# A change to a kernel

A Trainium2 kernel in Tile for eight cores. Each change is traced through the code before it is run; then its result is given, and at the end why.

## The inputs

From the reference program:

~~~python
kernel_name = 'mk_flamingo_gated_d1_seqx_r2_db0393'
~~~

The reference program's inputs, by name, type and shape, before any split over the cores:

~~~text
x: bfloat16 [16, 256, 512]
ctx_1024: bfloat16 [16, 256, 512]
g_xattn: bfloat16 [1]
g_ffn: bfloat16 [1]
L0_xattn_igate_w: bfloat16 [8, 1536]
L0_xattn_igate_b: bfloat16 [8]
L0_xattn_fgate_w: bfloat16 [8, 1536]
L0_xattn_fgate_b: bfloat16 [8]
L0_xattn_ln_scale: bfloat16 [512]
L0_ffn_router_w: bfloat16 [16, 512]
L0_ffn_expert_gate: bfloat16 [16, 512, 256]
L0_ffn_expert_up: bfloat16 [16, 512, 256]
L0_ffn_expert_down: bfloat16 [16, 256, 512]
L0_ffn_shared_gate: bfloat16 [512, 512]
L0_ffn_shared_up: bfloat16 [512, 512]
L0_ffn_shared_down: bfloat16 [512, 512]
~~~

## The kernel

This version passes the check below.

~~~python
from concourse import mybir
import concourse.bass as bass
from concourse.libnrt import PhysicalAddress, get_dma_mask_from_physical, logical_to_physical_core_id
F32 = mybir.dt.float32
F32R = mybir.dt.float32r
BF = mybir.dt.bfloat16
U32 = mybir.dt.uint32
ALU = mybir.AluOpType
ACTF = mybir.ActivationFunctionType
P = 128
D = 512
NH = 8
DH = 64
E = 16
CAP = 56
SP64 = 64
SL = E * CAP
HS = SL // 2
def input_shard_spec():
    c = ("core_a", "core_b", "hbm")
    return {"x": (c, None, None), "ctx_1024": (c, None, None)}
def kernel(tc, ins, outs):
    nc = tc.nc
    V, S, G, T, SP = nc.vector, nc.scalar, nc.gpsimd, nc.tensor, nc.sync
    out = outs[0]
    ins = {k: v[tuple(slice(None) for _ in v.shape)] for k, v in ins.items()}
    from contextlib import ExitStack
    with ExitStack() as st:
        cp = st.enter_context(tc.sbuf_pool(name="const", bufs=1))
        wp = st.enter_context(tc.sbuf_pool(name="wts", bufs=1))
        pp = st.enter_context(tc.sbuf_pool(name="pers", bufs=1))
        k2 = st.enter_context(tc.sbuf_pool(name="work2", bufs=2))
        wr = st.enter_context(tc.sbuf_pool(name="wrot", bufs=6))
        t3 = st.enter_context(tc.sbuf_pool(name="t3", bufs=6))
        dmp = st.enter_context(tc.sbuf_pool(name="dmp", bufs=5))
        k3 = st.enter_context(tc.sbuf_pool(name="work3", bufs=4))
        k1 = st.enter_context(tc.sbuf_pool(name="work1", bufs=1))
        k4 = st.enter_context(tc.sbuf_pool(name="work4", bufs=2))
        psA = st.enter_context(tc.psum_pool(name="psA", bufs=2))
        psO = st.enter_context(tc.psum_pool(name="psO", bufs=1))
        blk = tc.block(schedule_with_timeline_sim=True)
        blk.__enter__()
        S.preload_act_table_set("natural_log_exp_and_others")
        def bank(tag, dt=F32):
            n = 512 if dt != BF else 1024
            return psA.tile([P, n], dt, name=tag, tag=tag)
        xs = [pp.tile([P, 2, D], BF, name=f"x{b}") for b in range(2)]
        cs_ = [k2.tile([P, 2, D], BF, name=f"c{b}", tag="cm") for b in range(2)]
        graw = [dmp.tile([16, 768], BF, name="graw", tag="Dm") for _ in range(2)]
        rraw = dmp.tile([16, D], BF, name="rraw", tag="Dm")
        gbias = cp.tile([P, 16], BF, name="gbias")
        gg = cp.tile([P, 2], BF, name="gg")
        lnsc = dmp.tile([P, D], BF, name="lnsc", tag="Dm")
        SP.dma_start(out=xs[0][:], in_=ins["x"][0].rearrange("(n p) d -> p n d", p=P))
        S.dma_start(out=cs_[0][:], in_=ins["ctx_1024"][0].rearrange("(n p) d -> p n d", p=P))
        for n in range(2):
            S.dma_start(out=graw[n][0:8, :], in_=ins["L0_xattn_igate_w"][:, n * 768:(n + 1) * 768])
            SP.dma_start(out=graw[n][8:16, :], in_=ins["L0_xattn_fgate_w"][:, n * 768:(n + 1) * 768])
        SP.dma_start(out=xs[1][:], in_=ins["x"][1].rearrange("(n p) d -> p n d", p=P))
        SP.dma_start(out=cs_[1][:], in_=ins["ctx_1024"][1].rearrange("(n p) d -> p n d", p=P))
        SP.dma_start(out=gbias[:, 0:8], in_=ins["L0_xattn_igate_b"].unsqueeze(0).broadcast_to([P, 8]))
        SP.dma_start(out=gbias[:, 8:16], in_=ins["L0_xattn_fgate_b"].unsqueeze(0).broadcast_to([P, 8]))
        SP.dma_start(out=rraw[:], in_=ins["L0_ffn_router_w"])
        SP.dma_start(out=lnsc[:], in_=ins["L0_xattn_ln_scale"].unsqueeze(0).broadcast_to([P, D]))
        SP.dma_start(out=gg[:, 0:1], in_=ins["g_xattn"].unsqueeze(0).broadcast_to([P, 1]))
        SP.dma_start(out=gg[:, 1:2], in_=ins["g_ffn"].unsqueeze(0).broadcast_to([P, 1]))
        wsg = wp.tile([P, 4, D], BF, name="wsg")
        wsu = wp.tile([P, 4, D], BF, name="wsu")
        wsd = wp.tile([P, 4, D], BF, name="wsd")
        SP.dma_start(out=wsg[:], in_=ins["L0_ffn_shared_gate"].rearrange("(k p) i -> p k i", p=P))
        SP.dma_start(out=wsu[:], in_=ins["L0_ffn_shared_up"].rearrange("(k p) i -> p k i", p=P))
        def load_pair(pr):
            e = pr * 2
            tg = wr.tile([P, 2, 4, 256], BF, name="weg", tag="weg")
            tu = wr.tile([P, 2, 4, 256], BF, name="weu", tag="weu")
            td = wr.tile([P, 2, 2, D], BF, name="wed", tag="wed")
            SP.dma_start(out=tg[:], in_=ins["L0_ffn_expert_gate"][e:e + 2].rearrange("e (k p) i -> p e k i", p=P))
            SP.dma_start(out=tu[:], in_=ins["L0_ffn_expert_up"][e:e + 2].rearrange("e (k p) i -> p e k i", p=P))
            SP.dma_start(out=td[:], in_=ins["L0_ffn_expert_down"][e:e + 2].rearrange("e (k p) i -> p e k i", p=P))
            return tg, tu, td
        wpair = {pr: load_pair(pr) for pr in range(6)}
        SP.dma_start(out=wsd[:], in_=ins["L0_ffn_shared_down"].rearrange("(k p) i -> p k i", p=P))
        onesf = cp.tile([P, P], F32, name="onesf")
        V.memset(onesf[:], 1.0)
        idf = cp.tile([P, P], F32, name="idf")
        G.affine_select(out=idf[:], in_=onesf[:], pattern=[[1, P]], compare_op=ALU.is_equal, fill=0.0, base=0, channel_multiplier=-1)
        idb = cp.tile([P, P], BF, name="idb")
        V.tensor_copy(out=idb[:], in_=idf[:])
        mhalf = cp.tile([P, 2], F32, name="mhalf")
        V.memset(mhalf[:], -0.5)
        epsc = cp.tile([P, 2], F32, name="epsc")
        V.memset(epsc[:, 0:1], 1e-5)
        V.memset(epsc[:, 1:2], -2.0794415416798357)
        pm1 = cp.tile([P, NH, 2], F32, name="pm1")
        V.memset(pm1[:], -1.0)
        V.memset(pm1[:, :, 0:1], 1.0)
        onesb = cp.tile([P, P], BF, name="onesb")
        V.memset(onesb[:], 1.0)
        mneg = cp.tile([P, P], BF, name="mneg")
        V.memset(mneg[:], 0.0)
        zer = cp.tile([96, 1], F32, name="zer")
        V.memset(zer[:], 0.0)
        trif = cp.tile([P, P], F32, name="trif")
        G.affine_select(out=trif[:], in_=onesf[:], pattern=[[1, P]], compare_op=ALU.is_ge, fill=0.0, base=0, channel_multiplier=-1)
        sel8 = cp.tile([96, NH], F32, name="sel8")
        V.tensor_tensor(out=sel8[:], in0=idf[0:96, 0:8], in1=idf[0:96, 32:40], op=ALU.add)
        V.tensor_tensor(out=sel8[:], in0=sel8[:], in1=idf[0:96, 64:72], op=ALU.add)
        sel = cp.tile([96, NH, P], BF, name="sel")
        S.mul(out=sel[:], in_=sel8[:].unsqueeze(2).broadcast_to([96, NH, P]), mul=-1.0)
        aps = [pp.tile([P, 2, 3, 32], F32, name=f"ap{b}") for b in range(2)]
        for b in range(2):
            V.memset(aps[b][:], 0.0)
        G.affine_select(out=mneg[:], in_=mneg[:], pattern=[[1, P]], compare_op=ALU.is_ge, fill=-1e30, base=0, channel_multiplier=-1)
        trib = cp.tile([P, P], BF, name="trib")
        io16 = cp.tile([P, E], F32, name="io16")
        iot = cp.tile([P, CAP, E], BF, name="iot")
        wT = cp.tile([P, 12, 16], BF, name="wT")
        pw = bank("bk", BF)
        for c in range(12):
            T.transpose(pw[:, c * 16:c * 16 + 16], graw[c // 6][:, (c % 6) * P:(c % 6 + 1) * P], idb[0:16, 0:16])
        V.tensor_scalar(out=wT[:, 0:4].rearrange("p a b -> p (a b)"), in0=pw[:, 0:64], scalar1=8.0, scalar2=None, op0=ALU.mult)
        V.tensor_copy(out=wT[:, 4:12].rearrange("p a b -> p (a b)"), in_=pw[:, 64:192])
        wrT = cp.tile([P, 4, 16], BF, name="wrT")
        tg2 = cp.tile([P, 2], F32, name="tg2")
        scx = cp.tile([P, D], F32, name="scx")
        def late_consts():
            G.affine_select(out=trib[:], in_=onesb[:], pattern=[[1, P]], compare_op=ALU.is_ge, fill=0.0, base=-1, channel_multiplier=-1)
            G.iota(iot[:], pattern=[[1, CAP], [0, E]], base=1, channel_multiplier=0, allow_small_or_imprecise_dtypes=True)
            G.iota(io16[:], pattern=[[1, E]], base=0, channel_multiplier=0, allow_small_or_imprecise_dtypes=True)
            pw = bank("bk", BF)
            for c in range(4):
                T.transpose(pw[:, c * 16:c * 16 + 16], rraw[:, c * P:(c + 1) * P], idb[0:16, 0:16])
            V.tensor_copy(out=wrT[:].rearrange("p a b -> p (a b)"), in_=pw[:, 0:64])
            S.activation(out=tg2[:], in_=gg[:], func=ACTF.Exp, scale=2.0)
            V.tensor_scalar_add(out=tg2[:], in0=tg2[:], scalar1=1.0)
            V.reciprocal(out=tg2[:], in_=tg2[:])
            V.tensor_scalar(out=tg2[:], in0=tg2[:], scalar1=-2.0, scalar2=1.0, op0=ALU.mult, op1=ALU.add)
            V.tensor_scalar(out=scx[:], in0=lnsc[:], scalar1=tg2[:, 0:1], scalar2=None, op0=ALU.mult)
        def rstd2(b, mv, act, sixteen=False):
            w = mv.shape[1]
            rs = k2.tile([P, w], F32, name="rs", tag=f"rs{b}{w}")
            if act:
                S.activation(out=rs[:], in_=mv[:, :, 1], func=ACTF.Ln, bias=epsc[:, 0:1])
                S.activation(out=rs[:], in_=rs[:], func=ACTF.Exp, scale=-0.5, bias=epsc[:, 1:2] if sixteen else 0.0)
            else:
                V.tensor_scalar(out=rs[:], in0=mv[:, :, 1], scalar1=1e-5, scalar2=None, op0=ALU.add)
                G.tensor_tensor(out=rs[:], in0=rs[:], in1=mhalf[:, 0:w], op=ALU.pow)
            return rs
        def stats(b, srcs):
            mv = k2.tile([P, 2, 2], F32, name="mv", tag=f"mv{b}")
            for i, s in enumerate(srcs):
                stt = k2.tile([P, 6], F32, name="bst", tag=f"bst{b}")
                V.bn_stats(out=stt[:], in_=s)
                V.bn_aggr(out=mv[:, i, :], in_=stt[:])
            return mv
        st_ = [dict() for _ in range(2)]
        bg = ["bm", "bk"]
        cmax = pp.tile([1, 2], F32, name="cmax")
        cint = pp.tile([1, 1], mybir.dt.int32, name="cint")
        def stage1(b):
            d = st_[b]
            qh = t3.tile([P, 4, 256], BF, name="qh", tag="t3")
            ql = t3.tile([P, 4, 256], BF, name="ql", tag="t3")
            kT = t3.tile([P, 4, 256], BF, name="kT", tag="t3")
            va = k2.tile([P, 2, NH, 66], F32R, name=f"va{b}", tag="vg")
            gt = pp.tile([P, 2, 16], F32, name=f"gt{b}")
            d.update(qh=qh, ql=ql, kT=kT, va=va, gt=gt)
            mv = stats(b, [xs[b][:, i, :] for i in range(2)])
            rs = rstd2(b, mv, True, True)
            for i in range(2):
                tsl = slice(i * P, (i + 1) * P)
                pk = bank("bd", BF)
                for c in range(4):
                    T.transpose(pk[:, c * P:(c + 1) * P], cs_[b][:, i, c * P:(c + 1) * P], idb[:])
                S.copy(out=kT[:, :, tsl], in_=pk[:, 0:512].rearrange("p (c t) -> p c t", c=4))
            yield
            pts = []
            for i in range(2):
                tsl = slice(i * P, (i + 1) * P)
                q32 = k2.tile([P, D], F32, name="q32", tag=f"w512{b}")
                V.tensor_scalar(out=q32[:], in0=xs[b][:, i, :], scalar1=mv[:, i, 0:1], scalar2=rs[:, i:i + 1], op0=ALU.subtract, op1=ALU.mult)
                pt = bank(bg[b])
                pts.append(pt)
                for c in range(4):
                    T.transpose(pt[:, c * P:(c + 1) * P], q32[:, c * P:(c + 1) * P], idf[:])
                S.copy(out=qh[:, :, tsl], in_=pt[:].rearrange("p (c t) -> p c t", c=4))
            yield
            for i in range(2):
                tsl = slice(i * P, (i + 1) * P)
                V.tensor_tensor(out=ql[:, :, tsl], in0=pts[i][:].rearrange("p (c t) -> p c t", c=4), in1=qh[:, :, tsl], op=ALU.subtract)
            yield
            pg = bank(bg[b])
            for i in range(2):
                tsl = slice(i * P, (i + 1) * P)
                n = 0
                for (l, w0) in ((kT, 4), (kT, 8), (qh, 0), (ql, 0)):
                    for c in range(4):
                        T.matmul(pg[:, i * 16:i * 16 + 16], lhsT=l[:, c, tsl], rhs=wT[:, w0 + c, :], start=(n == 0), stop=(n == 15))
                        n += 1
            V.tensor_tensor(out=gt[:], in0=pg[:, 0:32].rearrange("p (i g) -> p i g", i=2), in1=gbias[:].unsqueeze(1).broadcast_to([P, 2, 16]), op=ALU.add)
            for i in range(2):
                G.tensor_copy(out=va[:, i, :, 0:64], in_=cs_[b][:, i, :].rearrange("p (h d) -> p h d", h=NH))
                G.tensor_copy(out=va[:, i, :, 64:66], in_=pm1[:])
            yield
        def stage2(b):
            d = st_[b]
            gt = d["gt"]
            f = gt[:, :, 8:16]
            ab = k2.tile([P, 2, 8], F32, name="ab", tag=f"ab{b}")
            S.activation(out=ab[:], in_=f, func=ACTF.Abs)
            S.activation(out=ab[:], in_=ab[:], func=ACTF.Exp, scale=-1.0)
            S.activation(out=ab[:], in_=ab[:], func=ACTF.Ln, bias=1.0)
            lf = k2.tile([P, 2, 8], F32, name="lf", tag=f"lf{b}")
            V.scalar_tensor_tensor(out=lf[:], in0=f, scalar=0.0, in1=ab[:], op0=ALU.min, op1=ALU.subtract)
            yield
            pc = bank(bg[b])
            T.matmul(pc[:, 0:8], lhsT=trif[:], rhs=lf[:, 0, :], start=True, stop=True)
            T.matmul(pc[:, 8:16], lhsT=onesf[:], rhs=lf[:, 0, :], start=True, stop=False)
            T.matmul(pc[:, 8:16], lhsT=trif[:], rhs=lf[:, 1, :], start=False, stop=True)
            csb = k2.tile([P, 2, 8], F32, name="csb", tag=f"csb{b}")
            ap = aps[b]
            for i in range(2):
                V.tensor_tensor(out=ap[:, i, :, 0:8], in0=gt[:, i, 0:8].unsqueeze(1).broadcast_to([P, 3, 8]),
                                in1=pc[:, i * 8:i * 8 + 8].unsqueeze(1).broadcast_to([P, 3, 8]), op=ALU.subtract)
            pa = bank(bg[b])
            for i in range(2):
                T.transpose(pa[0:96, i * P:(i + 1) * P], ap[:, i].rearrange("p g h -> p (g h)"), idf[:])
            V.tensor_copy(out=csb[:], in_=pc[:, 0:16].rearrange("p (i h) -> p i h", i=2))
            yield
            M = k1.tile([96, 256], F32, name="M", tag="M")
            V.tensor_tensor_scan(out=M[:], data0=zer[:].broadcast_to([96, 256]), data1=pa[0:96, 0:256], initial=-3e38, op0=ALU.add, op1=ALU.max)
            Ms = pp.tile([96, 256], BF, name=f"Ms{b}")
            r1 = k1.tile([96, 256], F32, name="r1", tag="r1")
            hb = k1.tile([96, 256], BF, name="hb", tag="hb")
            hb2 = k1.tile([96, 256], BF, name="hb2", tag="hb2")
            V.tensor_copy(out=hb[:], in_=M[:])
            S.copy(out=Ms[0:32], in_=M[0:32])
            V.tensor_tensor(out=r1[:], in0=M[:], in1=hb[:], op=ALU.subtract)
            S.copy(out=Ms[32:64], in_=r1[32:64])
            V.tensor_copy(out=hb2[64:96], in_=r1[64:96])
            V.tensor_tensor(out=Ms[64:96], in0=r1[64:96], in1=hb2[64:96], op=ALU.subtract)
            d.update(Ms=Ms, ap=ap, Dm=[None] * NH)
            yield
            pm = bank(bg[b])
            for i in range(2):
                T.transpose(pm[:, i * 8:i * 8 + 8], M[0:8, i * P:(i + 1) * P], idf[0:8, 0:8])
            emx = pp.tile([P, 2, 8], F32, name=f"emx{b}")
            V.tensor_tensor(out=csb[:], in0=csb[:], in1=pm[:, 0:16].rearrange("p (i h) -> p i h", i=2), op=ALU.add)
            S.activation(out=emx[:], in_=csb[:], func=ACTF.Exp, scale=-1.0)
            V.tensor_scalar_add(out=emx[:], in0=emx[:], scalar1=1e-6)
            d.update(emx=emx)
            yield
        def dmat(b, h):
            d = st_[b]
            Ms, ap = d["Ms"], d["ap"]
            if h % 2 == 0:
                d["Dpair"] = dmp.tile([P, 2, 512], F32, name="Dm", tag="Dm")
            Dh = d["Dpair"][:, h % 2, 0:384]
            pb = bank("bd")
            T.matmul(pb[:, 0:256], lhsT=sel[:, h, :], rhs=Ms[:, 0:256], start=True, stop=False)
            T.matmul(pb[:, 256:384], lhsT=sel[:, h, :], rhs=Ms[:, 128:256], start=False, stop=False)
            T.matmul(pb[:, 0:128], lhsT=idb[:], rhs=mneg[:], start=False, stop=False)
            T.matmul(pb[:, 256:384], lhsT=idb[:], rhs=mneg[:], start=False, stop=True)
            S.activation(out=Dh[:, 0:256], in_=pb[:, 0:256], func=ACTF.Exp, bias=ap[:, 0, 0, h:h + 1])
            S.activation(out=Dh[:, 256:384], in_=pb[:, 256:384], func=ACTF.Exp, bias=ap[:, 1, 0, h:h + 1])
            d["Dm"][h] = Dh
        def dmats(b):
            for h in range(NH):
                dmat(b, h)
                yield
        def stage3(b, early=False):
            d = st_[b]
            qh, ql, kT, va, emx = (d[k] for k in ("qh", "ql", "kT", "va", "emx"))
            hn = [k2.tile([P, NH, DH], F32, name="hn", tag=f"w512{b}") for i in range(2)]
            bst = [k2.tile([P, 2, 6], F32, name="bsth", tag=f"bsth{b}") for i in range(2)]
            if not early:
                dmat(b, 0)
                dmat(b, 1)
            def scores(pr):
                sc = [bank("bm"), bank("bm")]
                for (q, fl) in ((qh, 0), (ql, 1)):
                    for s, p0 in ((sc[0], 0), (sc[1], 64)):
                        ps = slice(p0, p0 + 64)
                        T.matmul(s[:, 0:256], lhsT=kT[ps, pr, 0:128], rhs=q[ps, pr, :], start=(fl == 0), stop=(fl == 1))
                for (q, fl) in ((qh, 0), (ql, 1)):
                    for s, p0 in ((sc[0], 0), (sc[1], 64)):
                        ps = slice(p0, p0 + 64)
                        T.matmul(s[:, 256:384], lhsT=kT[ps, pr, 128:256], rhs=q[ps, pr, 128:256], start=(fl == 0), stop=(fl == 1))
                return sc
            sc = scores(0)
            for g in range(2):
                o = psO.tile([P, 2, 512], F32, name="po", tag="po")
                for pr in (g * 2, g * 2 + 1):
                    hs = [pr * 2, pr * 2 + 1]
                    if not early and hs[1] + 2 < NH:
                        dmat(b, hs[0] + 2)
                        dmat(b, hs[1] + 2)
                    Cs = []
                    for j, h in enumerate(hs):
                        C = k3.tile([P, 384], F32R, name="C", tag="C")
                        V.tensor_tensor(out=C[:], in0=sc[j][:, 0:384], in1=d["Dm"][h], op=ALU.mult)
                        Cs.append(C)
                    if pr < 3:
                        sc = scores(pr + 1)
                    for h, C in zip(hs, Cs):
                        os = slice((h % 4) * 66, (h % 4) * 66 + 66)
                        T.matmul(o[:, 0, os], lhsT=C[:, 0:128], rhs=va[:, 0, h, :], start=True, stop=True)
                        T.matmul(o[:, 1, os], lhsT=C[:, 128:256], rhs=va[:, 0, h, :], start=True, stop=False)
                        T.matmul(o[:, 1, os], lhsT=C[:, 256:384], rhs=va[:, 1, h, :], start=False, stop=True)
                        yield
                ov = o[:, :, 0:264].rearrange("p i (h d) -> p i h d", h=4)
                den = k2.tile([P, 2, 4], F32, name="den", tag=f"den{b}")
                V.scalar_tensor_tensor(out=den[:], in0=ov[:, :, :, 64], scalar=1e-6, in1=emx[:, :, g * 4:g * 4 + 4], op0=ALU.add, op1=ALU.max)
                V.scalar_tensor_tensor(out=den[:], in0=ov[:, :, :, 65], scalar=1e-6, in1=den[:], op0=ALU.add, op1=ALU.max)
                V.reciprocal(out=den[:], in_=den[:])
                for i in range(2):
                    V.tensor_tensor(out=hn[i][:, g * 4:g * 4 + 4, :], in0=ov[:, i, :, 0:64], in1=den[:, i].unsqueeze(2).broadcast_to([P, 4, 64]), op=ALU.mult)
                for i in range(2):
                    V.bn_stats(out=bst[i][:, g, :], in_=hn[i][:, g * 4:g * 4 + 4, :].rearrange("p h d -> p (h d)"))
                yield
            d["x1"] = [pp.tile([P, D], F32, name=f"x1{b}{i}") for i in range(2)]
            hf = [hn[i][:].rearrange("p h d -> p (h d)") for i in range(2)]
            mv = k2.tile([P, 2, 2], F32, name="mv", tag=f"mv{b}")
            for i in range(2):
                V.bn_aggr(out=mv[:, i, :], in_=bst[i][:])
            rs = rstd2(b, mv, b == 0)
            d.update(hf=hf, hmv=mv, hrs=rs)
            yield
        def stage4(b):
            d = st_[b]
            xh = pp.tile([P, 4, 256], BF, name="xh", tag="xh")
            xl = t3.tile([P, 4, 256], BF, name="xl", tag="t3")
            xnb = [pp.tile([P, D], BF, name=f"xnb{b}{i}") for i in range(2)]
            Pm = [k2.tile([P, CAP, E], BF, name="Pm", tag="Pm") for i in range(2)]
            Pw = [k2.tile([P, E, SP64], BF, name="Pw", tag="Pw") for i in range(2)]
            for i in range(2):
                G.memset(Pw[i][:, :, CAP:SP64], 0.0)
            d.update(xh=xh, xnb=xnb, Pm=Pm, Pw=Pw)
            hf, hmv, hrs = d["hf"], d["hmv"], d["hrs"]
            for i in range(2):
                tsl = slice(i * P, (i + 1) * P)
                x1 = d["x1"][i]
                V.scalar_tensor_tensor(out=hf[i], in0=hf[i], scalar=hmv[:, i, 0:1], in1=scx[:], op0=ALU.subtract, op1=ALU.mult)
                V.scalar_tensor_tensor(out=x1[:], in0=hf[i], scalar=hrs[:, i:i + 1], in1=xs[b][:, i, :], op0=ALU.mult, op1=ALU.add)
                mv = k2.tile([P, 1, 2], F32, name="mvx", tag=f"mvx{b}")
                stt = k2.tile([P, 6], F32, name="bst", tag=f"bst{b}")
                V.bn_stats(out=stt[:], in_=x1[:])
                V.bn_aggr(out=mv[:, 0, :], in_=stt[:])
                rs = rstd2(b, mv, b == 0)
                xn = k2.tile([P, D], F32, name="xn", tag=f"w512{b}")
                V.tensor_scalar(out=xn[:], in0=x1[:], scalar1=mv[:, 0, 0:1], scalar2=rs[:], op0=ALU.subtract, op1=ALU.mult)
                G.tensor_copy(out=xnb[i][:], in_=xn[:])
                pt = bank("bm" if b else "bk")
                for c in range(4):
                    T.transpose(pt[:, c * P:(c + 1) * P], xn[:, c * P:(c + 1) * P], idf[:])
                S.copy(out=xh[:, :, tsl], in_=pt[:].rearrange("p (c t) -> p c t", c=4))
                V.tensor_tensor(out=xl[:, :, tsl], in0=pt[:].rearrange("p (c t) -> p c t", c=4), in1=xh[:, :, tsl], op=ALU.subtract)
                yield
            pl = bank("bm" if b else "bk")
            for i in range(2):
                tsl = slice(i * P, (i + 1) * P)
                n = 0
                for l in (xh, xl):
                    for c in range(4):
                        T.matmul(pl[:, i * 16:i * 16 + 16], lhsT=l[:, c, tsl], rhs=wrT[:, c, :], start=(n == 0), stop=(n == 7))
                        n += 1
            lg = k2.tile([P, 2, E], F32, name="lg", tag=f"lg{b}")
            V.tensor_copy(out=lg[:], in_=pl[:, 0:32].rearrange("p (i e) -> p i e", i=2))
            mx = k2.tile([P, 2, 8], F32, name="mx", tag=f"mx{b}")
            ix = k2.tile([P, 2, 8], U32, name="ix", tag=f"ix{b}")
            for i in range(2):
                V.max_with_indices(out_max=mx[:, i], out_indices=ix[:, i], in_=lg[:, i])
            ixf = k2.tile([P, 2, 2], F32, name="ixf", tag=f"ixf{b}")
            V.tensor_copy(out=ixf[:], in_=ix[:, :, 0:2])
            oh = k2.tile([P, 2, 2, E], BF, name="oh", tag=f"oh{b}")
            V.tensor_tensor(out=oh[:].rearrange("p i k e -> p (i k) e"), in0=io16[:].unsqueeze(1).broadcast_to([P, 4, E]),
                            in1=ixf[:].rearrange("p i k -> p (i k)").unsqueeze(2).broadcast_to([P, 4, E]), op=ALU.is_equal)
            Mk = k2.tile([P, 2, E], BF, name="Mk", tag=f"Mk{b}")
            V.tensor_tensor(out=Mk[:], in0=oh[:, :, 0], in1=oh[:, :, 1], op=ALU.add)
            pr = bank("bm" if b else "bk")
            T.matmul(pr[:, 0:16], lhsT=trib[:], rhs=Mk[:, 0, :], start=True, stop=True)
            T.matmul(pr[:, 16:32], lhsT=onesb[:], rhs=Mk[:, 0, :], start=True, stop=False)
            T.matmul(pr[:, 16:32], lhsT=trib[:], rhs=Mk[:, 1, :], start=False, stop=True)
            T.matmul(pr[:, 32:48], lhsT=onesb[:], rhs=Mk[:, 0, :], start=True, stop=False)
            T.matmul(pr[:, 32:48], lhsT=onesb[:], rhs=Mk[:, 1, :], start=False, stop=True)
            df = k2.tile([P, 2], F32, name="df", tag=f"df{b}")
            V.tensor_tensor(out=df[:], in0=mx[:, :, 0], in1=mx[:, :, 1], op=ALU.subtract)
            S.activation(out=df[:], in_=df[:], func=ACTF.Tanh, scale=0.5)
            with tc.high_priority():
                V.reduce_max(out=cmax[:, b:b + 1], in_=pr[0:1, 32:48], axis=mybir.AxisListType.X)
                if b:
                    V.tensor_tensor(out=cint[:], in0=cmax[:, 0:1], in1=cmax[:, 1:2], op=ALU.max)
            pos = pp.tile([P, 2, E], BF, name=f"pos{b}")
            V.scalar_tensor_tensor(out=pos[:], in0=pr[:, 0:32].rearrange("p (i e) -> p i e", i=2), scalar=1.0, in1=Mk[:], op0=ALU.add, op1=ALU.mult)
            for i in range(2):
                V.tensor_tensor(out=Pm[i][:], in0=iot[:],
                                in1=pos[:, i].unsqueeze(1).broadcast_to([P, CAP, E]), op=ALU.is_equal)
            yield
            w1 = k2.tile([P, 2, 2], F32, name="w1", tag=f"w1{b}")
            V.tensor_scalar(out=w1[:, :, 0], in0=df[:], scalar1=0.5, scalar2=0.5, op0=ALU.mult, op1=ALU.add)
            V.tensor_scalar(out=w1[:, :, 1], in0=df[:], scalar1=-0.5, scalar2=0.5, op0=ALU.mult, op1=ALU.add)
            wo = k2.tile([P, 2, 2, E], F32, name="wo", tag=f"wo{b}")
            V.tensor_tensor(out=wo[:].rearrange("p i k e -> p (i k) e"), in0=oh[:].rearrange("p i k e -> p (i k) e"),
                            in1=w1[:].rearrange("p i k -> p (i k)").unsqueeze(2).broadcast_to([P, 4, E]), op=ALU.mult)
            wg = pp.tile([P, 2, E], BF, name=f"wg{b}")
            d.update(pos=pos, wg=wg)
            V.tensor_tensor(out=wg[:], in0=wo[:, :, 0], in1=wo[:, :, 1], op=ALU.add)
            for i in range(2):
                G.tensor_tensor(out=Pw[i][:, :, 0:CAP].rearrange("p e s -> p s e"), in0=Pm[i][:], in1=wg[:, i].unsqueeze(1).broadcast_to([P, CAP, E]), op=ALU.mult)
            yield
        aTs = [pp.tile([P, 4 * CAP + 8], BF, name=f"aT{j}") for j in range(4)]
        nAT = [0]
        def next_aT():
            nAT[0] += 1
            return aTs[nAT[0] % 4]
        def extra_round(b):
            d = st_[b]
            xnb, pos, wg = d["xnb"], d["pos"], d["wg"]
            Pm = [t3.tile([P, CAP, E], BF, name="xPm", tag="t3") for i in range(2)]
            Pw = [t3.tile([P, E, SP64], BF, name="xPw", tag="t3") for i in range(2)]
            for i in range(2):
                V.memset(Pw[i][:, :, CAP:SP64], 0.0)
            V.tensor_scalar(out=pos[:], in0=pos[:], scalar1=float(-CAP), scalar2=None, op0=ALU.add)
            for i in range(2):
                V.tensor_tensor(out=Pm[i][:], in0=iot[:], in1=pos[:, i].unsqueeze(1).broadcast_to([P, CAP, E]), op=ALU.is_equal)
                V.tensor_tensor(out=Pw[i][:, :, 0:CAP].rearrange("p e s -> p s e"), in0=Pm[i][:], in1=wg[:, i].unsqueeze(1).broadcast_to([P, CAP, E]), op=ALU.mult)
            xg = pp.tile([P, 4, SL], BF, name="xg", tag="xg")
            Gt = k2.tile([P, 2, 8, P], BF, name="Gt", tag="vg")
            y = pp.tile([P, 8, D], BF, name="y", tag="y")
            for s in range(2):
                for c in range(4):
                    pd = bank("bd")
                    for i in range(2):
                        T.matmul(pd[:, 0:HS].rearrange("p (e s) -> p e s", e=8), lhsT=xnb[i][:, c * P:(c + 1) * P], rhs=Pm[i][:].rearrange("p s e -> p e s")[:, s * 8:(s + 1) * 8, :], start=(i == 0), stop=(i == 1))
                    V.tensor_copy(out=xg[:, c, s * HS:(s + 1) * HS], in_=pd[:, 0:HS])
            for i in range(2):
                pg = bank("bd", BF)
                for c in range(8):
                    T.transpose(pg[:, c * P:(c + 1) * P], Pw[i][:].rearrange("p e s -> p (e s)")[:, c * P:(c + 1) * P], idb[:])
                V.tensor_copy(out=Gt[:, i].rearrange("p c t -> p (c t)"), in_=pg[:])
            for e in range(E):
                tg = t3.tile([P, 4, 256], BF, name="xtg", tag="t3")
                tu = t3.tile([P, 4, 256], BF, name="xtu", tag="t3")
                td = t3.tile([P, 2, D], BF, name="xtd", tag="t3")
                SP.dma_start(out=tg[:], in_=ins["L0_ffn_expert_gate"][e].rearrange("(k p) i -> p k i", p=P))
                SP.dma_start(out=tu[:], in_=ins["L0_ffn_expert_up"][e].rearrange("(k p) i -> p k i", p=P))
                SP.dma_start(out=td[:], in_=ins["L0_ffn_expert_down"][e].rearrange("(k p) i -> p k i", p=P))
                gu = bank("bk")
                for j, w in enumerate((tg, tu)):
                    for c in range(2):
                        o0 = j * 128 + c * CAP
                        for k in range(4):
                            T.matmul(gu[:, o0:o0 + CAP], lhsT=w[:, k, c * P:(c + 1) * P], rhs=xg[:, k, e * CAP:(e + 1) * CAP], start=(k == 0), stop=(k == 3))
                sg = k4.tile([P, 256], BF, name="sg", tag="sg")
                S.activation(out=sg[:, 0:2 * CAP], in_=gu[:, 0:2 * CAP], func=ACTF.Silu)
                aT = aTs[e % 4]
                V.tensor_tensor(out=aT[:, 0:2 * CAP], in0=sg[:, 0:2 * CAP], in1=gu[:, 128:128 + 2 * CAP], op=ALU.mult)
                py = bank("bd")
                q = slice((e % 2) * 64, (e % 2) * 64 + 64)
                for c in range(2):
                    T.matmul(py[q, :], lhsT=aT[:, c * CAP:c * CAP + 64], rhs=td[:, c, :], start=(c == 0), stop=(c == 1))
                V.tensor_copy(out=y[q, e // 2, :], in_=py[q, :])
            for i in range(2):
                o = bank("bd")
                for c in range(8):
                    T.matmul(o[:], lhsT=Gt[:, i, c, :], rhs=y[:, c, :], start=(c == 0), stop=(c == 7))
                acc = mines[0][:, i, :] if b == 0 else d["x1"][i][:]
                V.scalar_tensor_tensor(out=acc, in0=o[:], scalar=tg2[:, 1:2], in1=acc, op0=ALU.mult, op1=ALU.add)
        def shared_up(b):
            d = st_[b]
            xh = d["xh"]
            ash = pp.tile([P, 4, 256], BF, name="ash", tag="ash")
            d["ash"] = ash
            for c0 in range(0, 4):
                gu = bank("bk")
                for j, w in enumerate((wsg, wsu)):
                    for k in range(4):
                        T.matmul(gu[:, j * 256:(j + 1) * 256], lhsT=w[:, k, c0 * P:(c0 + 1) * P], rhs=xh[:, k, :], start=(k == 0), stop=(k == 3))
                sg = k4.tile([P, 256], BF, name="sg", tag="sg")
                S.activation(out=sg[:], in_=gu[:, 0:256], func=ACTF.Silu)
                V.tensor_tensor(out=ash[:, c0, :], in0=sg[:], in1=gu[:, 256:512], op=ALU.mult)
                yield
        def shared_up_tile(b, i):
            d = st_[b]
            xh = d["xh"]
            tsl = slice(i * P, (i + 1) * P)
            if i == 0:
                d["ash"] = pp.tile([P, 4, 256], BF, name="ash", tag="ash")
            for c0 in (0, 2):
                gu = bank("bk")
                for j, w in enumerate((wsg, wsu)):
                    for c in range(2):
                        o0 = j * 256 + c * P
                        for k in range(4):
                            T.matmul(gu[:, o0:o0 + P], lhsT=w[:, k, (c0 + c) * P:(c0 + c + 1) * P], rhs=xh[:, k, tsl], start=(k == 0), stop=(k == 3))
                sg = k4.tile([P, 256], BF, name="sg", tag="sg")
                S.activation(out=sg[:], in_=gu[:, 0:256], func=ACTF.Silu)
                V.tensor_tensor(out=d["ash"][:, c0:c0 + 2, tsl], in0=sg[:].rearrange("p (c t) -> p c t", c=2),
                                in1=gu[:, 256:512].rearrange("p (c t) -> p c t", c=2), op=ALU.mult)
                yield
        turn = [0]
        def spare(b, dt=F32):
            turn[0] += b
            return bank("bm" if b and turn[0] % 2 else "bd", dt)
        def combine_cols(b, mine, i, order, c0, c1, ash_first):
            d = st_[b]
            o = spare(b)
            w = c1 - c0
            ops = [(d["Gt"][:, i, c, :], d["y"][:, c, c0:c1]) for c in order]
            sh = [(d["ash"][:, c, i * P:(i + 1) * P], wsd[:, c, c0:c1]) for c in range(4)]
            ops = sh + ops if ash_first else ops + sh
            for n, (l, r) in enumerate(ops):
                T.matmul(o[:, 0:w], lhsT=l, rhs=r, start=(n == 0), stop=(n == 11))
            V.scalar_tensor_tensor(out=mine[:, i, c0:c1], in0=o[:, 0:w], scalar=tg2[:, 1:2], in1=d["x1"][i][:, c0:c1], op0=ALU.mult, op1=ALU.add)
            yield
        def stage5(b, mine, order, evac, filler=()):
            d = st_[b]
            xnb, Pm, Pw = (d[k] for k in ("xnb", "Pm", "Pw"))
            xg = pp.tile([P, 4, SL], BF, name="xg", tag="xg")
            def dispatch(s):
                for c in range(4):
                    pd = spare(b)
                    for i in range(2):
                        T.matmul(pd[:, 0:HS].rearrange("p (e s) -> p e s", e=8), lhsT=xnb[i][:, c * P:(c + 1) * P], rhs=Pm[i][:].rearrange("p s e -> p e s")[:, s * 8:(s + 1) * 8, :], start=(i == 0), stop=(i == 1))
                    evac(c)(out=xg[:, c, s * HS:(s + 1) * HS], in_=pd[:, 0:HS])
                    yield
            yield from dispatch(0)
            Gt = k2.tile([P, 2, 8, P], BF, name="Gt", tag="vg")
            y = pp.tile([P, 8, D], BF, name="y", tag="y")
            d.update(Gt=Gt, y=y)
            def gate_up(pr):
                tgw, tuw, tdw = wpair[pr]
                gu = bank("bk")
                for j, w in enumerate((tgw, tuw)):
                    for e2 in range(2):
                        e = pr * 2 + e2
                        for c in range(2):
                            o0 = j * 256 + (e2 * 2 + c) * CAP
                            for k in range(4):
                                T.matmul(gu[:, o0:o0 + CAP], lhsT=w[:, e2, k, c * P:(c + 1) * P], rhs=xg[:, k, e * CAP:(e + 1) * CAP], start=(k == 0), stop=(k == 3))
                sg = k4.tile([P, 256], BF, name="sg", tag="sg")
                S.activation(out=sg[:, 0:4 * CAP], in_=gu[:, 0:4 * CAP], func=ACTF.Silu)
                aT = next_aT()
                V.tensor_tensor(out=aT[:, 0:4 * CAP], in0=sg[:, 0:4 * CAP], in1=gu[:, 256:256 + 4 * CAP], op=ALU.mult)
                return aT
            def down(pr, aT, n):
                tdw = wpair[pr][2]
                py = spare(b)
                for c in range(2):
                    for e2 in range(2):
                        T.matmul(py[e2 * 64:(e2 + 1) * 64, :], lhsT=aT[:, (e2 * 2 + c) * CAP:(e2 * 2 + c) * CAP + 64], rhs=tdw[:, e2, c, :], start=(c == 0), stop=(c == 1))
                evac(n)(out=y[:, pr, :], in_=py[:])
            groups = [order[i:i + 2] for i in range(0, 8, 2)]
            prev = None
            for gi, gr in enumerate(groups):
                cur = []
                for pr in gr:
                    cur.append((pr, gate_up(pr)))
                    yield
                if gi == 0:
                    yield from dispatch(1)
                    yield from filler
                if gi == 1:
                    for i in range(2):
                        pg = spare(b, BF)
                        for c in range(8):
                            T.transpose(pg[:, c * P:(c + 1) * P], Pw[i][:].rearrange("p e s -> p (e s)")[:, c * P:(c + 1) * P], idb[:])
                        (S.copy if i else V.tensor_copy)(out=Gt[:, i].rearrange("p c t -> p (c t)"), in_=pg[:])
                        yield
                for n, (pr, aT) in enumerate(prev or []):
                    down(pr, aT, n)
                    yield
                prev = cur
            for n, (pr, aT) in enumerate(prev):
                down(pr, aT, n)
                yield
            if b == 1:
                yield from combine_cols(b, mine, 0, order, 0, 256, True)
                yield from combine_cols(b, mine, 0, order, 256, D, True)
                yield from shared_up_tile(b, 1)
                yield from combine_cols(b, mine, 1, order, 0, 256, False)
                yield from combine_cols(b, mine, 1, order, 256, D, False)
                return
            for i in range(2):
                o = spare(b)
                for c in range(4):
                    T.matmul(o[:], lhsT=d["ash"][:, c, i * P:(i + 1) * P], rhs=wsd[:, c, :], start=(c == 0), stop=False)
                for n, c in enumerate(order):
                    T.matmul(o[:], lhsT=Gt[:, i, c, :], rhs=y[:, c, :], start=False, stop=(n == 7))
                if i == 1:
                    res = k2.tile([P, D], F32, name="res", tag="w5120")
                    S.activation(out=res[:], in_=o[:], func=ACTF.Copy, scale=tg2[:, 1:2])
                    G.tensor_tensor(out=mine[:, i, :], in0=res[:], in1=d["x1"][i][:], op=ALU.add)
                else:
                    V.scalar_tensor_tensor(out=mine[:, i, :], in0=o[:], scalar=tg2[:, 1:2], in1=d["x1"][i][:], op0=ALU.mult, op1=ALU.add)
                yield
        def chain(*gs):
            for g in gs:
                yield from g
        def run(*gs):
            for g in gs:
                for _ in g:
                    pass
        def weave(a, na, b, nb):
            a, b = iter(a), iter(b)
            la = lb = True
            while la or lb:
                for _ in range(na):
                    if la:
                        la = next(a, a) is not a
                for _ in range(nb):
                    if lb:
                        lb = next(b, b) is not b
        alt = lambda n: (V.tensor_copy if n % 2 else S.copy)
        onA = lambda n: S.copy
        def lz(f, *a):
            yield from f(*a)
        def late():
            late_consts()
            yield
        run(stage1(0))
        s11 = stage1(1)
        next(s11)
        run(stage2(0))
        next(s11)
        for t in aTs:
            V.memset(t[:], 0.0)
        weave(stage3(0), 1, chain(late(), s11, lz(stage2, 1)), 1)
        s31 = stage3(1, True)
        def take(g, n):
            for _ in range(n):
                next(g)
                yield
        weave(stage4(0), 1, chain(lz(dmats, 1), take(s31, 4)), 3)
        def loads(prs):
            t = {}
            for pr in prs:
                e = pr * 2
                tg = wr.tile([P, 2, 4, 256], BF, name="weg", tag="weg")
                tu = wr.tile([P, 2, 4, 256], BF, name="weu", tag="weu")
                SP.dma_start(out=tg[:], in_=ins["L0_ffn_expert_gate"][e:e + 2].rearrange("e (k p) i -> p e k i", p=P))
                SP.dma_start(out=tu[:], in_=ins["L0_ffn_expert_up"][e:e + 2].rearrange("e (k p) i -> p e k i", p=P))
                t[pr] = (tg, tu)
            for pr in prs:
                e = pr * 2
                td = wr.tile([P, 2, 2, D], BF, name="wed", tag="wed")
                SP.dma_start(out=td[:], in_=ins["L0_ffn_expert_down"][e:e + 2].rearrange("e (k p) i -> p e k i", p=P))
                wpair[pr] = t[pr] + (td,)
        def weave2(a, b, counts):
            b = iter(b)
            for j, _ in enumerate(a):
                for _ in range(counts[j] if j < len(counts) else counts[-1]):
                    next(b, None)
            for _ in b:
                pass
        loads((6, 7))
        mines = [k2.tile([P, 2, D], BF, name=f"mine{b}", tag="cm") for b in range(2)]
        weave2(chain(s31, lz(stage4, 1)), chain(lz(shared_up, 0), lz(stage5, 0, mines[0], list(range(8)), onA)), [1] * 6 + [3, 3, 4, 4, 4])
        tiles = [dmp.tile([P, 2, 1024], BF, name="wre", tag="Dm") for _ in range(5)]
        tg, tu = (t[:].rearrange("p e (k i) -> p e k i", k=4) for t in tiles[:2])
        td = tiles[2][:].rearrange("p e (k i) -> p e k i", k=2)
        SP.dma_start(out=tg, in_=ins["L0_ffn_expert_gate"][0:2].rearrange("e (k p) i -> p e k i", p=P))
        SP.dma_start(out=tu, in_=ins["L0_ffn_expert_up"][0:2].rearrange("e (k p) i -> p e k i", p=P))
        SP.dma_start(out=td, in_=ins["L0_ffn_expert_down"][0:2].rearrange("e (k p) i -> p e k i", p=P))
        wpair[0] = (tg, tu, td)
        tg1, tu1 = (t[:].rearrange("p e (k i) -> p e k i", k=4) for t in tiles[3:5])
        SP.dma_start(out=tg1, in_=ins["L0_ffn_expert_gate"][2:4].rearrange("e (k p) i -> p e k i", p=P))
        SP.dma_start(out=tu1, in_=ins["L0_ffn_expert_up"][2:4].rearrange("e (k p) i -> p e k i", p=P))
        blk.__exit__(None, None, None)
        fullest = nc.values_load(cint[0:1, 0:1], min_val=0, max_val=256)
        with tc.If(fullest > CAP):
            with tc.For_i(CAP, fullest, CAP):
                for b in range(2):
                    extra_round(b)
        td1 = wr.tile([P, 2, 2, D], BF, name="wed", tag="wed")
        SP.dma_start(out=td1[:], in_=ins["L0_ffn_expert_down"][2:4].rearrange("e (k p) i -> p e k i", p=P))
        wpair[1] = (tg1, tu1, td1)
        run(stage5(1, mines[1], [2, 3, 4, 5, 6, 7, 0, 1], alt, lz(shared_up_tile, 1, 0)))
        evw = nc.dram_tensor("evbuf", [2, 8, P, D], BF, kind="Internal")
        evh = nc.dram_tensor("evhalf", [4, 8, P, 256], BF, kind="Internal")
        outv = out.rearrange("(r b) (n p) d -> b n r p d", b=2, p=P)
        pieces = [[(0, 0, 0, D, evw[0]), (0, 1, 0, D, evw[1])], [(1, 0, 0, 256, evh[0])], [(1, 0, 256, D, evh[1])], [(1, 1, 0, 256, evh[2])], [(1, 1, 256, D, evh[3])]]
        with tc.collective(replica_groups=[list(range(8))], shared_outs=[p[4] for ps in pieces for p in ps], sems=5) as cc:
            for ci, ps in enumerate(pieces):
                for arm in tc.SwitchCoreId([mybir.EngineType.Pool, mybir.EngineType.SP], n=512):
                    rank = arm.logical % 8
                    base = arm.logical - rank
                    nd = arm.node_id_4
                    dst = logical_to_physical_core_id(base % 128, nd, trn_type="TRN2")
                    if rank:
                        pa = PhysicalAddress.from_phys(dst)
                        mask = get_dma_mask_from_physical(arm.pa.phys, dst)
                        for b, i, c0, c1, buf in ps:
                            cc.remote_dma(buf[rank], mines[b][:, i, c0:c1], remote_sem=cc.sems[ci], pid=pa.pnc, routing_id=arm.pa.rid, dma_engine_mask=mask)
                    else:
                        bufs = [p[4] for p in ps]
                        cc.wait_entry_barrier(synchronizes=bufs)
                        tot = 0
                        for r in range(1, 8):
                            src = logical_to_physical_core_id(base % 128 + r, nd, trn_type="TRN2")
                            tot += len(ps) * bin(get_dma_mask_from_physical(src, dst)).count("1")
                        cc.wait_inc(cc.sems[ci], tot, acquire=bufs)
                        for b, i, c0, c1, buf in ps:
                            SP.dma_start(out=outv[b, i, 0, :, c0:c1], in_=mines[b][:, i, c0:c1])
                            SP.dma_start(out=outv[b, i, 1:8, :, c0:c1], in_=buf[1:8])
~~~

## The check

Each version is built for the chip and then run in the instruction-level simulator with its race detector on. The run must end, and the outputs must be finite and agree with the reference within bounds. A version can fail by a data race, a semaphore race, a deadlock, NaN or inf, wrong values, a read of memory that it has not written, or a refusal by the build. The simulator fills memory that was never written with NaN and refuses most reads of bytes that still belong to an earlier tile. Tile gives a tile its slot at its first write; tiles of one tag take their slots in the order in which the code first writes them, while other ready work may be reordered; a deadlock over slots is found when the kernel is built.

## Change 1, to the kernel above

~~~diff
--- before.py
+++ after.py
@@ -132,25 +132,28 @@
                 T.transpose(pw[:, c * 16:c * 16 + 16], rraw[:, c * P:(c + 1) * P], idb[0:16, 0:16])
             V.tensor_copy(out=wrT[:].rearrange("p a b -> p (a b)"), in_=pw[:, 0:64])
             S.activation(out=tg2[:], in_=gg[:], func=ACTF.Exp, scale=2.0)
-            V.tensor_scalar_add(out=tg2[:], in0=tg2[:], scalar1=1.0)
+            pin(V.tensor_scalar_add(out=tg2[:], in0=tg2[:], scalar1=1.0))
             V.reciprocal(out=tg2[:], in_=tg2[:])
             V.tensor_scalar(out=tg2[:], in0=tg2[:], scalar1=-2.0, scalar2=1.0, op0=ALU.mult, op1=ALU.add)
             V.tensor_scalar(out=scx[:], in0=lnsc[:], scalar1=tg2[:, 0:1], scalar2=None, op0=ALU.mult)
+        def pin(ins, when=True):
+            if when:
+                tc.keep_in_program_order(ins)
         def rstd2(b, mv, act, sixteen=False):
             w = mv.shape[1]
             rs = k2.tile([P, w], F32, name="rs", tag=f"rs{b}{w}")
             if act:
-                S.activation(out=rs[:], in_=mv[:, :, 1], func=ACTF.Ln, bias=epsc[:, 0:1])
+                pin(S.activation(out=rs[:], in_=mv[:, :, 1], func=ACTF.Ln, bias=epsc[:, 0:1]), sixteen and b == 1)
                 S.activation(out=rs[:], in_=rs[:], func=ACTF.Exp, scale=-0.5, bias=epsc[:, 1:2] if sixteen else 0.0)
             else:
                 V.tensor_scalar(out=rs[:], in0=mv[:, :, 1], scalar1=1e-5, scalar2=None, op0=ALU.add)
                 G.tensor_tensor(out=rs[:], in0=rs[:], in1=mhalf[:, 0:w], op=ALU.pow)
             return rs
-        def stats(b, srcs):
+        def stats(b, srcs, held=False):
             mv = k2.tile([P, 2, 2], F32, name="mv", tag=f"mv{b}")
             for i, s in enumerate(srcs):
                 stt = k2.tile([P, 6], F32, name="bst", tag=f"bst{b}")
-                V.bn_stats(out=stt[:], in_=s)
+                pin(V.bn_stats(out=stt[:], in_=s), held)
                 V.bn_aggr(out=mv[:, i, :], in_=stt[:])
             return mv
         st_ = [dict() for _ in range(2)]
@@ -165,7 +168,7 @@
             va = k2.tile([P, 2, NH, 66], F32R, name=f"va{b}", tag="vg")
             gt = pp.tile([P, 2, 16], F32, name=f"gt{b}")
             d.update(qh=qh, ql=ql, kT=kT, va=va, gt=gt)
-            mv = stats(b, [xs[b][:, i, :] for i in range(2)])
+            mv = stats(b, [xs[b][:, i, :] for i in range(2)], b == 1)
             rs = rstd2(b, mv, True, True)
             for i in range(2):
                 tsl = slice(i * P, (i + 1) * P)
@@ -178,7 +181,8 @@
             for i in range(2):
                 tsl = slice(i * P, (i + 1) * P)
                 q32 = k2.tile([P, D], F32, name="q32", tag=f"w512{b}")
-                V.tensor_scalar(out=q32[:], in0=xs[b][:, i, :], scalar1=mv[:, i, 0:1], scalar2=rs[:, i:i + 1], op0=ALU.subtract, op1=ALU.mult)
+                q = V.tensor_scalar(out=q32[:], in0=xs[b][:, i, :], scalar1=mv[:, i, 0:1], scalar2=rs[:, i:i + 1], op0=ALU.subtract, op1=ALU.mult)
+                pin(q, b == 1)
                 pt = bank(bg[b])
                 pts.append(pt)
                 for c in range(4):
@@ -187,7 +191,7 @@
             yield
             for i in range(2):
                 tsl = slice(i * P, (i + 1) * P)
-                V.tensor_tensor(out=ql[:, :, tsl], in0=pts[i][:].rearrange("p (c t) -> p c t", c=4), in1=qh[:, :, tsl], op=ALU.subtract)
+                pin(V.tensor_tensor(out=ql[:, :, tsl], in0=pts[i][:].rearrange("p (c t) -> p c t", c=4), in1=qh[:, :, tsl], op=ALU.subtract), b == 1)
             yield
             pg = bank(bg[b])
             for i in range(2):
@@ -618,11 +622,13 @@
         def late():
             late_consts()
             yield
-        run(stage1(0))
-        s11 = stage1(1)
+        s10, s11 = stage1(0), stage1(1)
+        next(s10)
+        next(s10)
+        next(s11)
+        run(s10)
         next(s11)
         run(stage2(0))
-        next(s11)
         for t in aTs:
             V.memset(t[:], 0.0)
         weave(stage3(0), 1, chain(late(), s11, lz(stage2, 1)), 1)
~~~

### Trace

1. The diff, hunk by hunk.
 - Hunk 1: `pin(...)` around `tensor_scalar_add` on `tg2` in `late_consts` (VectorE); new helper `pin`, which calls `tc.keep_in_program_order(ins)`; the `Ln` in `rstd2` (ScalarE) pinned when `sixteen and b == 1`; `stats` gains `held`, which pins `bn_stats`.
 - Hunk 2: `stage1` passes `b == 1` as `held`.
 - Hunk 3: the `q32` `tensor_scalar` is pinned for b=1.
 - Hunk 4: the `ql` subtract, which reads PSUM `pts[i]`, is pinned for b=1.
 - Hunk 5: the emission order of `stage1(0)`, `stage1(1)` and `stage2(0)` changes; tags t3, bd, bm, bk and vg are touched.

2. Names. `pin` is defined after `late_consts` in the text, but `late_consts` runs only inside the first `weave`, so the closure is filled. The parameter `ins` hides the dictionary only inside `pin`. In `stage1`, `q` is a fresh local. No operand, dtype or shape changes. `tc.keep_in_program_order` is new to the file and its body is not printed; its name says that the instruction keeps its program place among the others, and only that reading is used below.

3. New emission order, by segments of `stage1` (1: kT, 2: q32, pts and qh, 3: ql, 4: pg, gt and va):
 - `next(s10)` twice: b0 segments 1 and 2.
 - `next(s11)`: b1 segment 1.
 - `run(s10)`: b0 segments 3 and 4, to the end.
 - `next(s11)`: b1 segment 2.
 - `run(stage2(0))`, the memsets, then the weave.

 Before the change, b0 ran whole, then b1 segment 1, stage2(0), and b1 segment 2.

4. Tag t3, six slots. First writes now come as kT0, qh0, kT1, ql0, qh1, ql1. That is six tiles for six slots, and the seventh (`xl` in `stage4(0)`) comes after stage3(0) has read the b0 tiles. Does the new order make an early tile wait? No, six fit. Tag vg is written only in segment 4, va0 before va1, with two slots. It closes.

5. Tags bd and bm. b1 segment 1 writes two `bank("bd", BF)` tiles while b0's `pts` sit in bm, and each `pk` is released by its own `S.copy` into kT. In bm, pts0[0] and pts0[1] are held across b1 segment 1; the first later bm request is `pg` in b0 segment 4, after the ql0 subtracts of segment 3. Those subtracts are not pinned and depend only on `pts` and `qh`. bm closes. Data for b1 segment 1 (`xs[1]`, `cs_[1]`) is written by the DMAs near the top.

6. Tag bk, two slots. The tiles in order of first write are:
 - the early `pw` of `wT`, read and released before segment work needs both slots;
 - pts1[0], pts1[1] (`bg[1]` is "bk"), written in b1 segment 2;
 - the `pw` of `late_consts`;
 - `pg` of b1, segment 4.

 When the `late_consts` transposes want a slot, pts1[0] and pts1[1] hold both. Each is read by `S.copy(out=qh...)` and then by the ql1 subtract, so each stays held until its ql1 subtract has run. The weave emits `stage3(0)` up to its first yield, then `late()`, then a second stage3 step, and only then s11 segment 3. So ql1 stands after `late_consts` in the text, though `late_consts` needs a slot that ql1 frees.

7. How did the base version get through this? Its text also had both b1 `pts` held before `late()`. There nothing tied ql1 to its place: it needs only `pts` and `qh`, so as ready work it could be issued ahead of the blocked `wrT` copy. The pw transposes then received the slot. That freedom is what made the order feasible, and hunk 4 addresses exactly that instruction.

8. Question: does pinning ql1 remove the freedom? VectorE's text order around it is:
 - `V.tensor_copy(out=wrT[:]..., in_=pw[:, 0:64])`
 - `tensor_scalar_add` on tg2 (now pinned)
 - `reciprocal`, `tensor_scalar` on tg2, `tensor_scalar` into `scx`
 - ql1 for i=0, i=1 (now pinned)

 The second stage3 step between `late()` and ql1 emits only matmuls, so `scx` is the direct VectorE predecessor of ql1. `scx` reads `tg2`, hence follows the pinned add. The pinned add has the `wrT` copy as its direct VectorE predecessor.

 Put together, with pinned meaning "not before its VectorE predecessor": ql1[0] after scx, after the tg2 chain, after the add, after the `wrT` copy. The copy reads `pw`, filled by four transposes on TensorE. Those need a bk slot, and the first to come free is pts1[0] or pts1[1]. Both are released only after ql1[0] or ql1[1]. That is a closed cycle.

9. Could another reading of the pin avoid the cycle? If pinned instructions are ordered only against other pinned ones, the VectorE chain is bn_stats1, q32_1, add, ql1. The add needs `S.activation` of `gg`, which needs no bk slot, so no cycle would arise. That reading leaves the single pinned `Ln` on ScalarE with no partner on its engine, and gives the first `bn_stats` nothing earlier to stand behind, so those pins would do little. Their use is plain if they hold an instruction behind the earlier work of its engine, here b0's copies and subtracts. The helper's body is not printed, so some doubt remains.

10. The other pins, briefly. bn_stats1 and Ln1 stand behind b0 segments 1 and 2, all of which can issue: bm has both slots free then. q32_1 stands behind ql0 and the gt add of b0, which can issue as in step 5. Its slots w5121 are two and first used here. None of these makes a cycle.

11. Races and values. The Trainium skill's PSUM page says that two engines on one bank and quadrant collide, so the new b0/b1 interleaving was checked: the tags keep b0 in bm and b1 in bk, distinct banks, and semaphores are inserted by the framework from tile accesses. Arithmetic is unchanged; no unwritten read is added.

12. Weighing. The only fault found is the slot cycle of steps 6 to 8: late `pw` in bk waits for ql1, while pinned ql1 stands behind the pinned tg2 add and the `wrT` copy that reads `pw`. If the pin acts as its name says on the engine, the cycle holds on every schedule and would be met when the kernel is built. The doubt is the narrower meaning of step 9. The forecast is a deadlock over slots.

Verdict before the run: it deadlocks (chance of passing: 39 in 100).

### Result

The version deadlocked.

~~~text
concourse.bass_interp.DeadlockException: Deadlock detected!
Tile Pw_1082 (needed by I-1084, InstMemset from kernel.py::341) is waiting for a slot of tag 'Pw' (without tag= or offset=, a tile's tag is its name) of pool 'work2' (bufs=2); all of that tag's slots are held by Pw_692, Pw_693.
Tile weg_903 (needed by I-905, InstDMACopy from kernel.py::647) is waiting for a slot of tag 'weg' (without tag= or offset=, a tile's tag is its name) of pool 'wrot' (bufs=6); all of that tag's slots are held by weg_161, weg_167, weg_173, weg_179, weg_185, weg_191.
Tile weu_904 (needed by I-906, InstDMACopy from kernel.py::648) is waiting for a slot of tag 'weu' (without tag= or offset=, a tile's tag is its name) of pool 'wrot' (bufs=6); all of that tag's slots are held by weu_162, weu_168, weu_174, weu_180, weu_186, weu_192.
Tile wed_911 (needed by I-912, InstDMACopy from kernel.py::653) is waiting for a slot of tag 'wed' (without tag= or offset=, a tile's tag is its name) of pool 'wrot' (bufs=6); all of that tag's slots are held by wed_163, wed_169, wed_175, wed_181, wed_187, wed_193.
Tile bk_491 (needed by I-492, InstMatmult from kernel.py::132) is waiting for a slot of tag 'bk' (without tag= or offset=, a tile's tag is its name) of pool 'psA' (bufs=2); all of that tag's slots are held by bk_372, bk_380.
Tile bm_858 (needed by I-860, InstMatmult from kernel.py::288) is waiting for a slot of tag 'bm' (without tag= or offset=, a tile's tag is its name) of pool 'psA' (bufs=2); all of that tag's slots are held by bm_843, bm_844.
If the tiles on a line above must be live at the same time, raise bufs= for their tag or give some of them another tag.
Core 0, ins I-493, InstMatmult from kernel.py::132 deadlocked waiting for instruction I-492, InstMatmult from kernel.py::132 to start in instruction I-493
Core 0, ins I-494, InstMatmult from kernel.py::132 deadlocked waiting for instruction I-493, InstMatmult from kernel.py::132 to start in instruction I-494
[cut]
~~~

## Trying a fix

Steps 6 to 8 found it. `bk_491`, needed by I-492 at line 132, is the `pw` of `late_consts`; `bk_372` and `bk_380` are b1's two `pts`, freed by the pinned `ql` subtracts. A repair must emit those subtracts before `late()`, which keeps every pin.

~~~diff
--- before.py
+++ after.py
@@ -630,4 +630,5 @@
         next(s11)
         run(stage2(0))
+        next(s11)
         for t in aTs:
             V.memset(t[:], 0.0)
~~~

The pinned `ql` subtracts now precede the `wrT` copy in the text. They need only `pts` and `qh` of b1, and the VectorE work before them, `stage2(0)`, takes its banks from bm. Both bk slots are thus free for `pw`, then `pg`. Tag t3 still holds six tiles. `stage2(1)` moves one weave step earlier, with its own bk banks. A stricter effect of the pin elsewhere remains the chief risk, and a small one. Chance of passing: 88 in 100.

The patched version passed the check.

The run confirms that this order passes the check with every pin kept; the patched version was not run on a chip. The patch cures the fault for the check. It gives up the emission of `ql` between steps of `stage3(0)`. "A repair must emit those subtracts before `late()`" is too strict: by the cycle of step 8, taking the pin off the two `ql` subtracts would also break it, at the cost of part of the change; that variant was not run.

## Why change 1 failed

The code and the message show that tag `bk` has two slots, and a tile gives its slot back only after its last use, here the `ql` subtract that reads it. In the passing kernel the text order of `late_consts` and the `ql` subtracts was the same, but the unpinned subtracts could be taken as ready work first. The lines on `Pw`, `weg`, `weu`, `wed` and `bm` name later tiles and are likely consequences.

On a chip. The build stops while the instructions are being ordered, so no program exists and nothing reaches a chip.

The trace in hindsight. The forecast was right, and steps 6 to 8 decided it. Two side remarks are too broad, without effect on the verdict: step 4 says that tag vg is written only in segment 4, but `Gt` in `stage5` and `extra_round` takes it too, and step 11 places b0 in bm and b1 in bk, but the `pk` tiles of both are in bd.

Steps 8 and 9 rested on a guess at `tc.keep_in_program_order`, whose body is not printed. Step 9's doubt, that pins order only against other pins, is settled against: that reading leaves no cycle, yet the build stopped at this slot, and the patched version, which keeps every pin and moves only the emission, passed. How far a pin reaches beyond its own engine stays open.

To carry over. When a change pins instructions to program order, check whether a pinned reader that must run before a slot of a tag is freed stands, in the text, behind work that needs another tile of that tag while all its slots are held; that it was free to move may be what kept the old order feasible.
